# A change to a kernel

A Trainium2 kernel in raw Bass. Each change is traced through the code before it is run; then its result is given, and at the end why.

## The inputs

The reference program's inputs, by name, type and shape:

~~~text
x: float32 [16, 32, 512]
ctx_4096: float32 [16, 512, 512]
L0_xattn_W_lin1: float32 [64, 256]
L0_xattn_b_lin1: float32 [64]
L0_xattn_W_lin2: float32 [64, 256]
L0_xattn_b_lin2: float32 [64]
L0_xattn_W_conv1: float32 [32, 64]
L0_xattn_W_conv2: float32 [64, 64]
L0_xattn_W_conv3: float32 [32, 128]
L0_attn_bv_q: float32 [4, 128]
L0_attn_bv_k: float32 [4, 128]
L0_attn_bv_v: float32 [4, 128]
L0_ffn_gate_w: float32 [8, 512]
L0_ffn_base_w: float32 [512, 512]
L0_ffn_base_b: float32 [512]
L0_ffn_lora_A: float32 [8, 16, 512]
L0_ffn_lora_B: float32 [8, 512, 16]
L1_xattn_Wq: float32 [512, 4096]
L1_xattn_Wk: float32 [512, 1024]
L1_xattn_Wv: float32 [512, 1024]
L1_xattn_Wo: float32 [4096, 512]
L1_xattn_q_norm_w: float32 [128]
L1_xattn_k_norm_w: float32 [128]
L1_attn_w_down: float32 [128, 512]
L1_attn_b_down: float32 [128]
L1_attn_w_up: float32 [512, 128]
L1_attn_b_up: float32 [512]
L1_attn_gate1: float32 []
L1_attn_hy_in_w: float32 [552, 128]
L1_attn_hy_conv_w: float32 [288, 1, 7]
L1_attn_hy_conv_b: float32 [288]
L1_attn_hy_dt_bias: float32 [4]
L1_attn_hy_A_log: float32 [4]
L1_attn_hy_D: float32 [4]
L1_attn_hy_fcD_w: float32 [4, 256]
L1_attn_hy_norm_w: float32 [256]
L1_attn_hy_out_w: float32 [128, 256]
L1_ffn_weight: float32 [512, 512]
L1_ffn_lora_A: float32 [8, 512, 16]
L1_ffn_lora_B: float32 [8, 16, 512]
L1_ffn_gw1: float32 [32, 512]
L1_ffn_gb1: float32 [32]
L1_ffn_ln_gamma: float32 [32]
L1_ffn_ln_beta: float32 [32]
L1_ffn_gw2: float32 [8, 32]
L1_ffn_gb2: float32 [8]
~~~

## The kernel

This version passes the check below. Parts that the changes do not touch are left out, as marked.

~~~python
from contextlib import ExitStack
import numpy as np
import concourse.bass as bass
from concourse import mybir
F32 = mybir.dt.float32
F16 = mybir.dt.float16
BF16 = mybir.dt.bfloat16
I32 = mybir.dt.int32
U32 = mybir.dt.uint32
ALU = mybir.AluOpType
ACT = mybir.ActivationFunctionType
AX = mybir.AxisListType
# ... lines 13 to 26 left out
BATCH_U = (8, 8, 8, 8, 8, 3)
U_MAX = 8
NB = len(BATCH_U)
# ... lines 30 to 61 left out
    for n, after in zip(numbers, numbers[1:] + [None]):
# ... lines 63 to 134 left out
def keys_and_weights(nc, g, d, w):
    B, N8, NC8 = LAT, 8, DIM // 8
    room, scratch, at = flat(w.perm).bitcast(F32), flat(w.values), [0]
    def sb(parts, shape, dt, start=None):
        words = int(np.prod(shape)) // (2 if dt is BF16 else 1)
        if start is None:
            start, at[0] = at[0], at[0] + words
        t = room[0:parts, start:start + words]
        if dt is not F32:
# ... lines 144 to 160 left out
        X, S = (sb(P, [3, METHODS, NC8], I32) for _ in range(2))
# ... lines 162 to 341 left out
def graph_layers(nc, g, d):
    with ExitStack() as st:
        w = named(tensors(nc, st, "a", (
# ... lines 345 to 359 left out
            ("stats", [P, 2, NB, 6], F32), ("sums", [P, 2, 2, 2, NB], F32), ("total", [P, 2, 2], F32),
# ... lines 361 to 368 left out
        s = semaphores(nc, st, "graph", "feat gathered raw centred centre swapped sorted centre16 x16 apart0 apart1 scored valued "
                       "vkept packed shifted exped normed placed attn mixed taken b7w b7r moments dev var rstd f parts "
                       "dstep pstep linear linear3 turned held squared table0 table1 diffed ranked perm out stored")
# ... lines 372 to 451 left out
def graph_rows(nc, g, d, w, s, first=False):
    runs = 2 * LAT
    NQ = runs * NB
    steps = NQ + NB
    half_u = U_MAX // 2
    rank_at = {0: ((0, 1), (2, 3), ()), 4: ((4, 5), (6, 7), (8, 9)), 5: ((10, 11), (12, 13), (14, 15))}
    def layer(r):
        return r // NS % 2
    def group(r):
        return r // (2 * NS) * NS + r % NS
    def second(n):
        return n // NS * 2 * NS + NS + n % NS
    def compares(r):
        return not layer(r) and group(r) + NS < LAT
    def ranks(r, k, turn):
        return rank_at[k][turn] if compares(r) and k in rank_at else ()
    def places(r, k):
        if layer(r):
            n, half = (group(r) // NS + 1) * NS + r % NS // 2, r % 2
            some = [UNITS // 2 * half + i for i in (range(2 * k, 2 * k + 2) if k < 2 else (k + 2,))]
        else:
            n = group(r) + 2 if r % NS < 2 else LAT
            some = range(3 * k, 3 * k + 3 if k < NB - 1 else UNITS)
        return [(n, i) for i in some] if n < LAT else []
    def variances(r):
        return r + 1 + sum(map(layer, range(r)))
    def made(r):
        return r + 1 if first else r
    def at_step(step):
        r, k = divmod(step, NB)
        return r, k, r - 1 if 1 <= r <= runs else None
    def pieces(q):
        step = 512 // (NCH * OUTS[layer(q // NB)])
        nu = BATCH_U[q % NB]
        return [range(u, min(u + step, nu)) for u in range(0, nu, step)]
    def halves(q):
        nu = BATCH_U[q % NB]
        return [range(u, min(u + half_u, nu)) for u in range(0, nu, half_u)]
    before, scored = [0], [0]
    for q in range(NQ):
        before.append(before[-1] + len(pieces(q)))
# ... lines 493 to 495 left out
    def slots(q):
        return NCH * BATCH_U[q % NB]
    def valid(k):
        return BATCH_U[k] * BLK if k < NB - 1 else P * KNN - U_MAX * BLK * k
    def held(q):
        r, k = divmod(q, NB)
        return group(r) * NB + k
    def table_sem(x):
        return (s.table0, s.table1)[x % 2]
    with nc.Block() as block:
        @block.sync
        def _(sp):
# ... lines 508 to 536 left out
            for step in range(steps):
                r, k, done = at_step(step)
                set_apart(step + 2)
                if k == 3 and r + 1 < runs and compares(r + 1):
                    load_ranks(group(r + 1))
                if k == 1 and 2 <= r <= runs and layer(r - 2):
                    j = group(r - 2)
# ... lines 544 to 549 left out
        def _(pool):
            link = chain(pool, s.pstep)
            def differences(q):
                if q >= NQ:
                    return
                r, k = divmod(q, NB)
# ... lines 556 to 583 left out
            def split(r):
                if made(r) > 1:
                    pool.wait_ge(s.gathered, made(r) - 1)
                if layer(r):
                    pool.wait_ge(s.turned, group(r) + 1)
                    src = w.fn[:, r % 2]
                else:
                    src = g.xnT[:, :, group(r) * C_IN:(group(r) + 1) * C_IN]
# ... lines 592 to 603 left out
            differences(1)
            for step in range(steps):
                r, k, done = at_step(step)
                differences(step + 2)
                if k == 4 and done is not None:
                    l = layer(done)
                    pool.wait_ge(s.var, variances(done))
                    link(pool.tensor_tensor(w.rstd[:, :], w.var[:, :], w.half[:, :], ALU.pow))
                    pool.tensor_scalar(w.offset[:, :], w.bias[:, l:l + 1], w.meanb[:, 0:1], w.rstd[:, 0:1],
                                       ALU.subtract, ALU.mult).then_inc(s.rstd, 1)
                if k == 5 and done is not None and layer(done):
                    pool.wait_ge(s.var, variances(done) + 1)
                    link(pool.tensor_tensor(w.r3[:, :], w.mv3[:, 1:2], w.half[0:32, :], ALU.pow))
                    pool.tensor_scalar(w.offset3[:, :], w.mv3[:, 0:1], w.r3[:, 0:1], -1.0,
                                       ALU.mult, ALU.mult).then_inc(s.rstd, 1)
                if step >= NQ:
                    continue
                if k == 0:
                    if r + 1 < runs:
                        split(r + 1)
                    for n, _ in places(r, k)[:1]:
                        if n >= NS:
                            pool.wait_ge(s.gathered, second(n - NS))
                            pool.wait_ge(s.ranked, UNITS * (n - NS + 1))
                for n, i in places(r, k):
                    place(pool, g, w, s, n % NS, i)
        @block.scalar
        def _(act):
            def keep_raw(r):
                act.wait_ge(s.gathered, made(r))
                act.copy(w.raw[:, F_LEFT:F_LEFT + DIM], g.ps[:, 2, :])
                act.copy(w.raw[:, F_LEFT + DIM:F_LEFT + DIM + TAIL],
                         g.ps[:, 2, DIM - 1:DIM].broadcast_to([P, TAIL])).then_inc(s.raw, 1)
                act.wait_ge(s.centred, made(r))
                act.copy(w.centre[:, r % 2, :, 0:P],
                         g.ps[:, 3, :].rearrange("p (h n) -> p h n", h=HEADS)).then_inc(s.centre, 1)
            def keep_sorted(r):
                act.wait_ge(s.swapped, made(r))
                for bank in range(2):
                    ins = act.copy(flat(w.sorted[:, r % 2, 2 * bank:2 * bank + 2]), g.ps[:, 2 + bank, 0:2 * F_COLS])
                ins.then_inc(s.sorted, 1)
                act.wait_ge(s.centre, made(r))
                act.copy(w.centre16[:, r % 2, :, 0:P], w.centre[:, r % 2, :, 0:P]).then_inc(s.centre16, 1)
            def keep_values(q, n):
                us, cols = pieces(q)[n], NCH * OUTS[layer(q // NB)]
                i = before[q] + n
                act.wait_ge(s.valued, i + 1)
                if q >= 3:
                    act.wait_ge(s.mixed, q - 2)
                act.copy(w.values[:, q % 3, us[0] * cols:(us[-1] + 1) * cols],
                         g.ps[:, 4 + i % 2, 0:len(us) * cols]).then_inc(s.vkept, 1)
            def take_sign(x, i):
                u = UNITS * x + i
                if i == 0 and x >= 2:
                    act.wait_ge(s.perm, UNITS * (x - 1))
                act.wait_ge(s.diffed, u + 1)
                act.activation(g.ps[:, 2 + u % 2, :], g.ps[:, 2 + u % 2, :], ACT.Sign,
                               accum_out=w.rank[:, x % NS, i:i + 1]).then_inc(s.ranked, 1)
            def take_signs(q, turn):
                r, k = divmod(q, NB)
                for i in ranks(r, k, turn):
                    take_sign(group(r), i)
            def put_in_place(q):
                act.wait_ge(s.normed, q + 1)
                if q >= 1:
                    act.wait_ge(s.attn, q)
                for a in range(3):
                    ins = act.mul(custom(w.full[:, :], KNN * a, [[HD, slots(q)], [1, KNN]]),
                                  w.e[:, q % 2, 0:slots(q), :], g.own[:, a:a + 1])
                ins.then_inc(s.placed, 1)
            def square(q):
                if not 0 <= q < NQ or not layer(q // NB):
                    return
                r, k = divmod(q, NB)
                act.wait_ge(s.held, held(q) + 1)
                for half in range(2):
                    h = w.h[:, half, 0:valid(k)]
                    if half:
                        act.wait_ge(s.squared, 2 * held(q) + 1)
                    act.activation(w.squares[:, 0:valid(k)], h, ACT.Square, bias=w.pivot[:, r % 2, half:half + 1],
# ... lines 684 to 694 stand in the diff
                if k == 3 and r + 1 < runs:
                    keep_sorted(r + 1)
            def normalise_features(r):
                l = layer(r)
                act.wait_ge(s.rstd, variances(r))
                f = w.f[:, 0:2, :] if l else w.feat1[:, r % NS:r % NS + 1, :]
                act.activation(f, w.peak[:, r % 2, 0:l + 1, 0:P], ACT.Identity, bias=w.offset[:, 0:1],
                               scale=w.rstd[:, 0:1]).then_inc(s.linear, 1)
            def finish_rows(r):
                act.wait_ge(s.rstd, variances(r) + 1)
                if group(r):
                    act.wait_ge(s.stored, 16 * group(r))
                act.activation(w.o32[:, :], g.ps[0:32, 7, :], ACT.Identity, bias=w.offset3[:, 0:1],
                               scale=w.r3[:, 0:1]).then_inc(s.linear3, 1)
                act.wait_ge(s.linear3, group(r) + 1)
                act.sem_inc(s.b7r)
            if first:
                keep_raw(0)
                keep_sorted(0)
                return
            take_over(0)
            for step in range(steps):
                r, k, done = at_step(step)
                if 1 <= step <= NQ:
                    put_in_place(step - 1)
                if step < NQ:
                    act.wait_ge(s.shifted, step + 1)
# ... lines 722 to 728 stand in the diff
                if k == 5 and done is not None and layer(done):
                    finish_rows(done)
        @block.tensor
        def _(pe):
            writes = [0]
            def bank7():
                if writes[0]:
                    pe.wait_ge(s.b7r, writes[0])
                writes[0] += 1
            def gather_some(r, some):
                for i in some:
                    p, c = divmod(i, NCH)
                    for m in range(METHODS):
                        ins = pe.matmul(g.ps[C_IN * m:C_IN * (m + 1), 2, :], w.parts[:, p, c, :],
                                        w.perm[:, r % NS, m, c, :], start=(i == 0), stop=(i == 3 * NCH - 1),
                                        skip_group_check=True)
                return ins
            def gather_early(r):
                pe.wait_ge(s.parts, made(r))
                if not layer(r) and group(r) >= 2:
                    pe.wait_ge(s.perm, UNITS * (group(r) - 1))
                if made(r) > 1:
                    pe.wait_ge(s.sorted, made(r) - 1)
                if not first and compares(r - 1):
                    pe.wait_ge(s.ranked, UNITS * group(r - 1) + rank_at[0][1][-1] + 1)
                gather_some(r, range(GATHER_EARLY))
            def gather_late(r):
                x = r % NS
                gather_some(r, range(GATHER_EARLY, 3 * NCH)).then_inc(s.gathered, 1)
                if layer(r):
                    feat = w.feat1[:, x, :]
                else:
                    feat = w.feat0[:, x, :]
                    pe.wait_ge(s.feat, 16 * NCH * (1 if first else group(r)))
                for h in range(HEADS):
                    ins = pe.matmul(g.ps[:, 3, h * P:(h + 1) * P], g.copies[:, h, :], feat, start=True, stop=True)
                ins.then_inc(s.centred, 1)
            def swap(r):
                pe.wait_ge(s.raw, made(r))
                for h in range(HEADS):
                    if h == 2:
                        pe.wait_ge(s.centre, made(r))
                    for c in range(NCH):
                        ins = pe.matmul(g.ps[HD * c:HD * (c + 1), 2 + h // 2, (h % 2) * F_COLS:(h % 2 + 1) * F_COLS],
                                        g.pick[:, h, :], w.raw[:, P * c:P * c + F_COLS], start=True, stop=True,
                                        skip_group_check=True)
                ins.then_inc(s.swapped, 1)
            def compare(r, i):
                x = group(r)
                u = UNITS * x + i
                if i == 0:
                    pe.wait_ge(table_sem(x), 16 * METHODS * (x // 2 + 1))
                    if r:
                        pe.wait_ge(s.sorted, r)
                if u >= 2:
                    pe.wait_ge(s.ranked, u - 1)
                if i == rank_at[4][0][0]:
                    pe.wait_ge(s.sorted, r + 1)
                key_differences(pe, g.ps[:, 2 + u % 2, :], w.rk[:, x % 2], i).then_inc(s.diffed, 1)
            def compare_some(r, k, turn):
                for i in ranks(r, k, turn):
                    compare(r, i)
            def centre_term(r):
                l = layer(r)
                if made(r):
                    pe.wait_ge(s.centre16, made(r))
                bank7()
                for half in range(l + 1):
                    order = [(p, h) for p in range(3) for h in range(HEADS)]
                    for i, (p, h) in enumerate(order):
                        ins = pe.matmul(g.ps[:, 7, 256 * half:256 * half + P + 1],
                                        w.wcen[l][:, p, h, P * half:P * (half + 1)],
                                        w.centre16[:, r % 2, h, 0:P + 1], start=(i == 0), stop=(i == len(order) - 1))
                ins.then_inc(s.b7w, 1)
            def scores(q):
                for bank, us in enumerate(halves(q)):
                    if q:
                        pe.wait_ge(s.packed, scored[q - 1] + min(bank + 1, len(halves(q - 1))))
                    pe.matmul(g.ps[:, bank, :], g.identb[:, :], flat(g.mask), start=True, stop=False,
                              skip_group_check=True)
# ... lines 809 to 818 left out
            def values(q):
                l = layer(q // NB)
                cols = NCH * OUTS[l]
                for n, us in enumerate(pieces(q)):
# ... lines 823 to 833 left out
            def attention(q):
                if not 0 <= q < NQ:
                    return
                o = OUTS[layer(q // NB)]
# ... lines 838 to 841 left out
                for u in range(BATCH_U[q % NB]):
# ... lines 843 to 868 left out
                    pe.matmul(at, w.w3b[:, c, :], w.feat1[:, x, :], start=False, stop=False, skip_group_check=True)
                    ins = pe.matmul(at, w.w3c[:, c % 2, :], w.f[:, c // 2, :], start=False, stop=True,
                                    skip_group_check=True)
                ins.then_inc(s.b7w, 1)
            if first:
                gather_early(0)
                gather_late(0)
                swap(0)
                return
            for step in range(steps):
                r, k, done = at_step(step)
                if step < NQ:
                    scores(step)
                    compare_some(r, k, 0)
                    values(step)
                    compare_some(r, k, 1)
                attention(step - 2)
                if step < NQ:
                    compare_some(r, k, 2)
                if step < NQ:
                    if k == 0:
                        centre_term(r)
                    if k == 1 and r + 1 < runs:
                        gather_early(r + 1)
                    if k == 2 and r + 1 < runs:
                        gather_late(r + 1)
                    if k == 3 and r + 1 < runs:
                        swap(r + 1)
                if done is None:
                    continue
                if k == 3:
                    pe.wait_ge(s.moments, done + 1)
                    average(layer(done), lambda half: w.mv[:, half, 0:1])
                if k == 4:
                    pe.wait_ge(s.dev, done + 1)
                    average(layer(done), lambda half: w.dev[:, half, 1:2])
                if k == 5:
                    if not layer(done):
                        turn_features(done)
                    else:
                        convolve(done)
        @block.vector
        def _(dve):
            link = chain(dve, s.dstep)
            reads = [0]
            def bank7():
                reads[0] += 1
                dve.wait_ge(s.b7w, reads[0])
            def shift(q):
                n = slots(q)
                e = w.e[:, q % 2, 0:n, :]
                for bank, us in enumerate(halves(q)):
                    dve.wait_ge(s.scored, scored[q] + bank + 1)
                    a, b = NCH * us[0], NCH * (us[-1] + 1)
                    dve.tensor_reduce(w.e[:, q % 2, a:b, :], custom(g.ps[:, bank, :], 0, [[HD, b - a], [1, KNN], [KNN, 3]]),
                                      AX.X, ALU.max).then_inc(s.packed, 1)
                dve.wait_ge(s.packed, scored[q + 1])
                link(dve.tensor_reduce(w.rmax[:, q % 2, 0:n], e, AX.X, ALU.max))
                dve.tensor_tensor(e, e, w.rmax[:, q % 2, 0:n, None].broadcast_to([P, n, KNN]),
                                  ALU.subtract).then_inc(s.shifted, 1)
            def normalise(q):
                n = slots(q)
                e = w.e[:, q % 2, 0:n, :]
                dve.wait_ge(s.exped, q + 1)
                link(dve.tensor_reduce(w.rsum[:, q % 2, 0:n], e, AX.X, ALU.add))
                link(dve.reciprocal(w.rsum[:, q % 2, 0:n], w.rsum[:, q % 2, 0:n]))
                dve.tensor_tensor(e, e, w.rsum[:, q % 2, 0:n, None].broadcast_to([P, n, KNN]),
                                  ALU.mult).then_inc(s.normed, 1)
            def turn_weights(q):
                if not 0 <= q < NQ:
                    return
                dve.wait_ge(s.placed, q + 1)
                if q >= 2:
                    dve.wait_ge(s.mixed, q - 1)
                dve.transpose(w.fullT[:, q % 2, 0:HD * slots(q)], w.full[:, 0:HD * slots(q)]).then_inc(s.attn, 1)
            def keep_outputs(q):
                if not 0 <= q < NQ:
                    return
                r, k = divmod(q, NB)
                l, nu = layer(r), BATCH_U[k]
# ... lines 949 to 954 stand in the diff
                        custom(w.h[:, half], 0, [[BLK, nu], [KNN, 3], [1, KNN]]),
                        custom(g.ps[:, 6, :], 256 * half, [[HD, nu], [KNN, 3], [1, KNN]]), w.scale[:, l:l + 1],
                        custom(w.cterm[:, r % 2, half], 3 * U_MAX * k, [[3, nu], [1, 3], [0, KNN]]), ALU.mult, ALU.add,
                        accum_out=w.sums[:, r % 2, half, 0, k:k + 1] if whole else None)
                    if half < l:
                        link(ins)
                ins.then_inc(s.taken, 1)
                dve.wait_ge(s.taken, q + 1)
                if l:
                    if k == NB - 1:
                        link(dve.tensor_reduce(w.sums[:, r % 2, :, 0, k], w.h[:, :, 0:valid(k)], AX.X, ALU.add))
                    if k == 0:
                        link(dve.tensor_scalar(w.pivot[:, r % 2, :], w.sums[:, r % 2, :, 0, 0], -1.0 / valid(0), None,
                                               ALU.mult))
                    dve.sem_inc(s.held)
                if not l:
                    link(dve.bn_stats(w.stats[:, r % 2, k, :], w.h[:, 0, 0:valid(k)]))
                link(dve.tensor_reduce(w.peak[:, r % 2, 0:l + 1, 3 * U_MAX * k:3 * (U_MAX * k + nu)],
                                       w.h[:, 0:l + 1, 0:nu * BLK].rearrange("p a (n j) -> p a n j", j=KNN), AX.X, ALU.max))
            def moments(r):
                if not layer(r):
                    dve.bn_aggr(w.mv[:, 0, :], flat(w.stats[:, r % 2])).then_inc(s.moments, 1)
                else:
                    dve.wait_ge(s.squared, 2 * (group(r) + 1) * NB)
                    link(dve.tensor_reduce(w.total[:, :, :], w.sums[:, r % 2], AX.X, ALU.add))
                    link(dve.tensor_scalar(w.total[:, :, :], w.total[:, :, :], 1.0 / (P * KNN), None, ALU.mult))
                    link(dve.tensor_copy(w.mv[:, :, 0], w.total[:, :, 0]))
                    link(dve.tensor_tensor(w.total[:, :, 0], w.total[:, :, 0], w.pivot[:, r % 2, :], ALU.add))
                    link(dve.tensor_tensor(w.total[:, :, 0], w.total[:, :, 0], w.total[:, :, 0], ALU.mult))
                    dve.tensor_tensor(w.mv[:, :, 1], w.total[:, :, 1], w.total[:, :, 0],
                                      ALU.subtract).then_inc(s.moments, 1)
                dve.wait_ge(s.moments, r + 1)
            def deviations(r):
                l = layer(r)
                bank7()
                dve.tensor_copy(w.mean[:, :], g.ps[:, 7, 0:1]).then_inc(s.b7r, 1)
                dve.wait_ge(s.b7r, reads[0])
                link(dve.tensor_scalar(w.dev[:, 0:l + 1, 0], w.mv[:, 0:l + 1, 0], w.mean[:, 0:1], None, ALU.subtract))
                link(dve.tensor_tensor(w.dev[:, 0:l + 1, 0], w.dev[:, 0:l + 1, 0], w.dev[:, 0:l + 1, 0], ALU.mult))
                dve.tensor_tensor(w.dev[:, 0:l + 1, 1], w.dev[:, 0:l + 1, 0], w.mv[:, 0:l + 1, 1],
                                  ALU.add).then_inc(s.dev, 1)
            def variance(r):
                l = layer(r)
                bank7()
                dve.tensor_scalar(w.var[:, :], g.ps[:, 7, 0:1], LN_EPS, None, ALU.add).then_inc(s.b7r, 1)
                dve.wait_ge(s.b7r, reads[0])
                dve.tensor_scalar(w.meanb[:, :], w.mean[:, :], w.bias[:, l:l + 1], None, ALU.add).then_inc(s.var, 1)
            def keep_turned(r):
                bank7()
                if group(r) >= 2:
                    dve.wait_ge(s.parts, second(group(r) - 2))
                dve.tensor_copy(flat(w.fn[:, r % 2]), g.ps[:, 7, 0:P]).then_inc(s.turned, 1)
                dve.wait_ge(s.turned, group(r) + 1)
                dve.sem_inc(s.b7r)
            def row_moments(r):
                bank7()
                link(dve.bn_stats(w.st3[:, :], g.ps[0:32, 7, :]))
                link(dve.bn_aggr(w.mv3[:, :], w.st3[:, :]))
                dve.tensor_scalar(w.mv3[:, 1:2], w.mv3[:, 1:2], LN_EPS, None, ALU.add).then_inc(s.var, 1)
            def leak_features(r):
                f = flat(w.f[:, 0:2, :] if layer(r) else w.feat1[:, r % NS:r % NS + 1, :])
                dve.wait_ge(s.linear, r + 1)
                dve.scalar_tensor_tensor(f, f, 0.2, f, ALU.mult, ALU.max).then_inc(s.f, 1)
            def leak_rows(r):
                dve.wait_ge(s.linear3, group(r) + 1)
                dve.scalar_tensor_tensor(w.o32[:, :], w.o32[:, :], 0.2, w.o32[:, :], ALU.mult, ALU.max).then_inc(s.out, 1)
            def keep_centre_term(r):
                bank7()
                l = layer(r)
                dve.tensor_copy(w.cterm[:, r % 2, 0:l + 1, 0:P + 1],
                                g.ps[:, 7, :].rearrange("p (a n) -> p a n", a=2)[:, 0:l + 1, 0:P + 1]).then_inc(s.b7r, 1)
            if first:
                return
            for step in range(steps):
                r, k, done = at_step(step)
                if step < NQ:
                    shift(step)
                if done is not None and k == 5:
                    leak_features(done)
                if k == 0 and r >= 2 and layer(r - 2):
                    leak_rows(r - 2)
                if done is not None and k == 3:
                    deviations(done)
                if done is not None and k == 4:
                    variance(done)
                keep_outputs(step - 2)
                turn_weights(step - 1)
                if step < NQ:
                    normalise(step)
                    if k == 0:
                        keep_centre_term(r)
                if done is not None:
                    if k == 5 and not layer(done):
# ... lines 1048 to 1054 stand in the diff
def add_point_attention(nc, g, d, w):
    with ExitStack() as st:
        s = semaphores(nc, st, "addp", "loaded added")
        y = st.enter_context(nc.sbuf_tensor("addp_y", [P, NT, DIM], F32))
        with nc.Block() as block:
            @block.sync
            def _(sp):
                for t in range(NT):
                    sp.dma_start(y[:, t, :], d.xatt[t * P:(t + 1) * P, :]).then_inc(s.loaded, 16)
                load_cross_weights(sp, d, w)
            @block.vector
            def _(dve):
                dve.wait_ge(s.loaded, 16 * NT)
                dve.tensor_tensor(flat(g.x), flat(g.x), flat(y), ALU.add).then_inc(s.added, 1)
        release(nc, s)
def bound_attention(nc, g, d):
    with ExitStack() as st:
        def sb(name, shape, dt=F32):
            return st.enter_context(nc.sbuf_tensor("ba_" + name, shape, dt))
        s = semaphores(nc, st, "ba", "loaded step signs bound turned query values scored gate masked mixed added")
        vec = sb("vec", [NCH, 3, P])
        sgn = sb("sgn", [NCH, 3, P])
        zero = sb("zero", [NCH, 3, P])
        alpha = sb("alpha", [NCH, 3])
        sel = sb("sel", [NCH, NCH, P])
        causal = sb("causal", [P, P])
        qk = sb("qk", [P, NCH])
        qc = sb("qc", [P, NCH])
        query = sb("query", [P, NCH, ROWS])
        value = sb("value", [P, NT, DIM])
        gate = sb("gate", [P, NT, NCH, P])
        with nc.Block() as block:
            @block.sync
            def _(sp):
                sp.dma_start(vec[:, :, :], d.bind).then_inc(s.loaded, 16)
                sp.dma_start(sel[:, :, :], d.sel4).then_inc(s.loaded, 16)
                sp.dma_start(causal[:, :], d.causal).then_inc(s.loaded, 16)
            @block.scalar
            def _(act):
                act.wait_ge(s.loaded, 48)
                act.sign(sgn[:, :, :], vec[:, :, :]).then_inc(s.signs, 1)
                for t in range(NT):
                    act.wait_ge(s.scored, t + 1)
                    act.activation(flat(gate[:, t]), g.ps[:, 2 + t, :], ACT.Sigmoid,
                                   scale=4.0 * float(P) ** -0.5).then_inc(s.gate, 1)
            @block.tensor
            def _(pe):
                pe.wait_ge(s.bound, 1)
                pe.transpose(g.ps[:, 0, 0:NCH], vec[:, 0, :], g.ident[0:NCH, 0:NCH])
                pe.transpose(g.ps[:, 0, NCH:2 * NCH], vec[:, 1, :], g.ident[0:NCH, 0:NCH])
                for h in range(NCH):
                    ins = pe.matmul(g.ps[:, 1, h * P:(h + 1) * P], sel[:, h, :], vec[:, 2, :], start=True, stop=True)
                ins.then_inc(s.turned, 1)
                for t in range(NT):
                    pe.wait_ge(s.query, NCH)
                    for h in range(NCH):
                        ins = pe.matmul(g.ps[:, 2 + t, h * P:(h + 1) * P], g.xnT[:, h, t * P:(t + 1) * P],
                                        query[:, h, t * P:(t + 1) * P], start=True, stop=True)
                    ins.then_inc(s.scored, 1)
                for t in range(NT):
                    pe.wait_ge(s.masked, t + 1)
                    pe.wait_ge(s.values, NT)
                    if t >= 2:
                        pe.wait_ge(s.added, t - 1)
                    for h in range(NCH):
                        ins = pe.matmul(g.ps[:, 6 + t % 2, h * P:(h + 1) * P], gate[:, t, h, :],
                                        value[:, t, h * P:(h + 1) * P], start=True, stop=True)
                    ins.then_inc(s.mixed, 1)
            @block.vector
            def _(dve):
                link = chain(dve, s.step)
                dve.wait_ge(s.loaded, 48)
                link(dve.tensor_reduce(alpha[:, :], vec[:, :, :], AX.X, ALU.add, apply_absolute_value=True))
                link(dve.tensor_scalar(alpha[:, :], alpha[:, :], 1.0 / P, None, ALU.mult))
                dve.wait_ge(s.signs, 1)
                mean = alpha[:, :, None].broadcast_to([NCH, 3, P])
                link(dve.tensor_tensor(sgn[:, :, :], sgn[:, :, :], mean, ALU.mult))
                link(dve.tensor_scalar(zero[:, :, :], sgn[:, :, :], 0.0, None, ALU.is_equal))
                link(dve.tensor_tensor(zero[:, :, :], zero[:, :, :], mean, ALU.mult))
                link(dve.tensor_tensor(sgn[:, :, :], sgn[:, :, :], zero[:, :, :], ALU.add))
# ... lines 1135 to 1309 left out
Q_HEADS, KV_HEADS, GROUP = 32, 8, 4
CTX = 512
# ... lines 1312 to 1369 left out
def project_latents(nc, g, d, w, st):
    def sb(name, shape, dt=F32):
        return st.enter_context(nc.sbuf_tensor("pl_" + name, shape, dt))
    s = semaphores(nc, st, "pl", "consts xhi x16 step wq16 pstep split q sq ms ln root scaled hi done "
# ... lines 1374 to 1385 left out
    with nc.Block() as block:
# ... lines 1387 to 1474 left out
        def _(dve):
# ... lines 1476 to 1496 left out
            for h in range(n_heads):
# ... lines 1498 to 1505 left out
                dve.tensor_tensor(dst[:, 1, :], whole[:, :], dst[:, 0, :], ALU.subtract).then_inc(s.done, 1)
                dve.wait_ge(s.done, h + 1)
# ... lines 1508 to 1518 left out
def attend(nc, g, d, w, st):
# ... lines 1520 to 1523 left out
    NB, HALF = CTX // P, KV_HEADS // 2
# ... lines 1525 to 1530 left out
    t.V = sb("V", [P, NB + 1, 2, KV_HEADS * P], F16)
# ... lines 1532 to 1539 left out
    t.PT = spare[:, CTX + P:CTX + P + 2 * (NB + 1) * P].bitcast(F16).rearrange("p (x a n) -> p x a n", x=2, a=2)
    turned = flat(g.ps[:, 5:7, :])[:, 0:(NB + 1) * P]
# ... lines 1542 to 1550 left out
    with nc.Block() as block:
# ... lines 1552 to 1555 left out
        def _(dve):
            dve.memset(t.V[:, NB], 0.0)
# ... lines 1558 to 1563 left out
    with nc.Block() as block:
        @block.sync
        def _(sp):
# ... lines 1567 to 1572 left out
            for b in range(LAT):
                for half in range(2):
# ... lines 1575 to 1577 left out
                    sp.dma_start(t.V[0:TOK, NB, :, cols],
# ... lines 1579 to 1627 left out
        def _(pe):
# ... lines 1629 to 1664 left out
            def turn(j):
# ... lines 1666 to 1668 left out
                for n in range(NB):
                    pe.transpose(g.ps[:, 5, n * P:(n + 1) * P], t.pr[:, j % 2, n * P:(n + 1) * P], g.ident[:, :])
                pe.transpose(g.ps[0:TOK, 6, 0:P], t.pr[:, j % 2, CTX:KV], g.ident[:, :]).then_inc(s.turned, 1)
            def mix(j):
# ... lines 1673 to 1679 left out
                for n in range(NB + 1):
# ... lines 1681 to 1683 left out
                    ins = pe.matmul(g.ps[:, 7, 0:P], t.V[:, n, 1, h * P:(h + 1) * P], t.PT[:, j % 2, 0, at],
                                    start=False, stop=(n == NB))
# ... lines 1686 to 2263 left out
~~~

## The check

Each version is built for the chip and then run in the instruction-level simulator with its race detector on. The run must end, and the outputs must be finite and agree with the reference within bounds. A version can fail by a data race, a semaphore race, a deadlock, NaN or inf, wrong values, a read of memory that it has not written, or a refusal by the build. The simulator fills memory that was never written with NaN and refuses most reads of bytes that still belong to an earlier tile.

## Change 1, to the kernel above

~~~diff
--- before.py
+++ after.py
@@ -684,11 +684,14 @@
                                    accum_out=w.sums[:, r % 2, half, 1, k:k + 1]).then_inc(s.squared, 1)
             def take_over(q):
                 if q >= NQ:
+                    square(q - 3)
                     return
                 r, k = divmod(q, NB)
                 take_signs(q, 0)
                 for n in range(len(pieces(q))):
                     keep_values(q, n)
+                    if n == min(2, len(pieces(q))) - 1:
+                        square(q - 3)
                 take_signs(q, 1)
                 if k == 2 and r + 1 < runs:
                     keep_raw(r + 1)
@@ -722,7 +725,6 @@
                     e = w.e[:, step % 2, 0:slots(step), :]
                     act.activation(flat(e), flat(e), ACT.Exp, scale=INV_SQRT_HD).then_inc(s.exped, 1)
                     take_signs(step, 2)
-                square(step - 2)
                 take_over(step + 1)
                 if k == 4 and done is not None:
                     normalise_features(done)
@@ -949,6 +951,8 @@
                 dve.wait_ge(s.mixed, q + 1)
                 if l and held(q):
                     dve.wait_ge(s.squared, 2 * held(q))
+                if r and not l and k == 0 and layer(r - 1):
+                    dve.wait_ge(s.squared, 2 * (group(r - 1) + 1) * NB)
                 whole = l and k < NB - 1
                 for half in range(l + 1):
                     ins = dve.scalar_tensor_tensor(
@@ -1048,7 +1052,7 @@
                         keep_turned(done)
                     if k == 5 and layer(done):
                         row_moments(done)
-                if done is not None and k == 1:
+                if done is not None and k == 2:
                     moments(done)
             leak_rows(runs - 1)
     release(nc, s)
~~~

### Trace

1. The hunks.
   - `take_over`, `q >= NQ` branch: gains `square(q - 3)`.
   - `take_over`, piece loop: `square(q - 3)` is issued after piece `min(2, len(pieces(q))) - 1`. `square` touches `w.h`, `w.squares`, `w.pivot`, `w.sums`, `s.held` and `s.squared`.
   - Scalar step loop: `square(step - 2)` goes.
   - `keep_outputs`: a new vector wait on `s.squared` for layer 0, `k == 0`, after a layer-1 run.
   - Vector loop: `moments(done)` moves from `k == 1` to `k == 2`. It touches `w.total`, `w.mv`, `w.sums`, `w.stats`, `w.pivot`, `s.squared`, `s.moments` and, through `link`, `s.dstep`.

2. Is every square still issued exactly once? `take_over(step + 1)` gives q-3 = step-2, the old index. `take_over(0)` gives -3, and `if not 0 <= q < NQ` returns. At step NQ-1, q = NQ takes the new branch and squares NQ-3; step NQ+1 squares NQ-1. Later values return. `pieces(q)` is never empty, since the smallest batch has 3 units, so the `n ==` test matches once whether there are one, two or more pieces. The order of squares is unchanged, so `2 * held(q) + 1` still names half 0 of that square.

3. Can the later position close a cycle? On step s the scalar queue now runs `take_signs(s+1, 0)` and up to two `keep_values(s+1, n)` before `square(s-2)`. The vector `keep_outputs(s-1)` at step s+1 waits for that square. The pieces come from `values(s+1)` on the tensor queue, after `scores(s+1)` and before `attention(s-1)`. `scores(s+1)` waits for `s.packed` of s, from `shift(s)`, which opens vector step s. Nothing printed there waits for `square(s-2)`. The wait `s.mixed, q - 2` with q = s+1 asks for s-1, which `attention(s-2)` gives on tensor step s. Tensor attention at s-2 needs the outputs of s-3 taken at most, and those need `square(s-4)`, issued on scalar step s-2. The chain runs strictly backwards.

4. What about more than two pieces? Piece 2 of `values` can need a value bank freed; pieces 0 and 1 have been copied by then. After them `square(s-2)` waits for `held(s-2)+1`, given by vector step s, whose tensor work `attention(s-2)` precedes `values(s+1)` in the queue. Lines 823 to 833 are left out; the printed waits give no return edge.

5. Do the signs moved ahead of the square matter? `take_sign` waits for `s.diffed` from `compare` on the same tensor step, which waits for earlier `s.ranked`, `s.sorted` and table loads. `s.perm` comes from the pool; its printed waits are on gathered, ranked, turned and earlier variances. None needs the postponed square of that step.

6. Moving `moments`: it held the wait `2 * (group(r) + 1) * NB` at the end of (r, k=1). `keep_outputs` of (r,0) runs at step (r,2), now before it, and overwrites `w.h` half 0 while the last square of run r-1 may read it. If run r is layer 1, `if l and held(q)` waits for 2*held(q). If run r is layer 0 after layer 1, the new line waits. With NS = 4, which the `places` shape suggests, r = 8: `layer(7)` is 1, group(7) = 3, value 2*4*6 = 48, exactly two per batch over four groups. For general NS the value likewise counts all layer-1 batches through r-1. A run after layer 0 has no square to protect against.

7. Can that new wait hang? The last square (r-1,5) sits in `take_over` of (r,2), after its first pieces. Those follow `scores(r,2)` on the tensor queue, which in its printed waits needs only `shift(r,1)`. Vector waits in step (r,2), after `shift`. No cycle.

8. Does any buffer lose its order? `keep_outputs(r,0)` writes `w.stats`, `w.sums`, `w.pivot` and `w.peak` at r % 2; `moments(r-1)` reads the other parity. The same parity returns in run r+1, whose first output is at its k=2, long after. `w.total` is used only in `moments`, linked up to its last use, which the `s.moments` self-wait covers. `w.mv` of the previous run was read by the tensor `average` at k=3, and `deviations` waited on `s.b7w` for it.

9. Scalar writes to `w.squares`: half 0 of a new square follows `s.held`, which the vector increments only after `s.squared >= 2*held(q)`. The two writes stay ordered across the layer-0 gap too.

10. Consumers of moments: the tensor wait `s.moments, done + 1` is at the end of step (r,3), and `deviations` is in vector step (r,3). Step (r,2) precedes both. For the last run, r = runs, steps NQ to NQ+5 include k=2, so it is issued. Its squares are done by scalar step NQ+1. The `s.moments` self-wait r+1 keeps its count.

11. Semaphores: `s.squared` is incremented only by scalar and `s.moments` only by vector; more squares by k=2 only exceed a `wait_ge`. No operand changed.

12. Weighing: no fault was found. The riskiest access is the layer-0 overwrite of `w.h` before `moments`, closed by `dve.wait_ge(s.squared, 2 * (group(r - 1) + 1) * NB)`. The forecast is a pass, with residual risk in the left-out waits.

Verdict before the run: it passes the check (chance of passing: 91 in 100).

### Result

The version passed the check.

## Why change 1 passed

A near version failed with a data race:

~~~text
RaceCondition: Single-core race (core 0)
WRITE(a_h) without proper synchronization with prior op READ(a_h) which is Activation instruction #562, but this WRITE is only synchronized with Activation instructions through #559.
Prior Instruction I-6241 : ACT Activation wait:S[graph_held]>=24 out=[dt.bfloat16@a_squares_set:[[240, 128], [1, 80]], dt.float32@a_sums_set+35:[[48, 128], [1, 1]]] in=[dt.float32@a_h_set:[[480, 128], [1, 80]], dt.float32@a_pivot_set+2:[[4, 128], [1, 1]], 1, 0] func=ActivationFunctionType.Square  update:S[graph_squared]++1
[cut]
~~~

From that version to this one:

~~~diff
--- before.py
+++ after.py
@@ -952,4 +952,6 @@
                 if l and held(q):
                     dve.wait_ge(s.squared, 2 * held(q))
+                if r and not l and k == 0 and layer(r - 1):
+                    dve.wait_ge(s.squared, 2 * (group(r - 1) + 1) * NB)
                 whole = l and k < NB - 1
                 for half in range(l + 1):
~~~

The weak point is `w.h` when a layer-0 run follows a layer-1 run. Formerly `moments(r - 1)` ran at `k == 1` and waited for all earlier squares before `keep_outputs` wrote (r, 0) at step (r, 2). Now it comes after that write, and `if l and held(q)` skips layer 0. The added wait on `2 * (group(r - 1) + 1) * NB` closes the gap.

The near version lacks only that wait. Its message fits the count: `graph_held>=24` means held 23, so group 3, k 5. `a_sums_set+35` is 24+6+5, so parity 1, half 0, squares column, k 5. `a_pivot_set+2` agrees. The reader is therefore the half-0 square of run 7's last batch. The write is likely the first `keep_outputs` of run 8; the message does not print it.

At vector step (8, 1), `normalise` waits for the scalar Exp of that step, which is issued before `take_over` emits this square. That wait therefore does not cover it. The new threshold is 2·4·6 = 48, which covers both halves. The rule is from code and message: a write to `w.h` needs a wait that covers the last square reading it.

On a chip. No chip run of this version is shown, and a pass in the simulator leaves that open.

The trace in hindsight. The forecast was right. Step 6 decided it: it found that moving `moments` loses its wait before the (r, 0) write, and that the new line replaces it with 48. Step 6 took NS = 4 as a guess; with NS 4, run 7 is group 3, which agrees with the message. Step 3's "needs the outputs of s-3 taken at most" and step 7's "needs only `shift(r,1)`" rest on left-out tensor lines. Step 4 admitted the same for the value banks, and step 5's source of `s.perm` is not printed. The result settles that none of these hangs or races in the simulator.

To carry over. When a call containing a semaphore wait moves later past a buffer write, check for each kind of run, especially a change of layer, whether another wait still covers the last reader on the other engine.
